# A change to a kernel

A Trainium2 kernel in raw Bass for eight cores. Each change is traced through the code before it is run; then its result is given, and at the end why.

## The inputs

The reference program's inputs, by name, type and shape, before any split over the cores:

~~~text
x: float32 [8, 64, 256]
ctx_768: float32 [8, 1601, 192]
L0_xattn_Wq: float32 [256, 1024]
L0_xattn_Wk: float32 [192, 1024]
L0_xattn_Wv: float32 [192, 1024]
L0_xattn_Wo: float32 [1024, 256]
L0_xattn_bo: float32 [256]
L0_attn_norm_w: float32 [256]
L0_attn_x_proj_w: float32 [144, 256]
L0_attn_dt_proj_w: float32 [256, 16]
L0_attn_dt_proj_b: float32 [256]
L0_attn_A_log: float32 [256, 64]
L0_attn_D: float32 [256]
L0_attn_out_proj_w: float32 [256, 256]
L0_ffn_weight: float32 [256, 256]
L0_ffn_bias: float32 [256]
~~~

## The kernel

This version passes the check below. Parts that the changes do not touch are left out, as marked.

~~~python
from contextlib import ExitStack
import numpy as np
import concourse.bass as bass
import concourse.mybir as mybir
F32 = mybir.dt.float32
F32R = mybir.dt.float32r
I32 = mybir.dt.int32
ALU = mybir.AluOpType
ACT = mybir.ActivationFunctionType
AX = mybir.AxisListType
P = 128
NCORES = 8
NQ, DM = 64, 256
NK, DC = 1601, 192
HEADS, DH = 16, 64
INNER = HEADS * DH
PAIRS = INNER // P
DT = DC - P
STATE, RANK = 64, 16
LN_EPS, RMS_EPS = 1e-5, 1e-6
FP6_MAX, FP6_BLOCK, SCALE_FLOOR = 7.5, 32, 1e-30
ROUND = 1.5 * 2.0 ** 23
KT = -(-NK // P)
KLAST = NK - (KT - 1) * P
NKP = NK + NK % 2
NG = 4
GROUPS = [(-(-KT * g // NG), -(-KT * (g + 1) // NG) - -(-KT * g // NG)) for g in range(NG)]
CHUNKS = [(k * P, min(n * P, NK - k * P)) for k, n in GROUPS]
RH, RW = DC + 2, 2 * DC + 2
PARTS = [(0, 32), (32, 32)]
NP = len(PARTS)
LAST = NP - 1
TILES = HEADS * NQ // P
TILE_PART = [p for p, (_, n) in enumerate(PARTS) for _ in range(HEADS * n // P)]
FIRST_TILE = [HEADS * q0 // P for q0, _ in PARTS]
LAST_TILE = [HEADS * (q0 + n) // P - 1 for q0, n in PARTS]
HEADS_IN = [P // n for _, n in PARTS]
RUNS = []
# ... lines 39 to 43 left out
NS = [512 // n for _, n in PARTS]
SG = [STATE // s for s in NS]
NCH = [2 * s for s in SG]
CH0 = [sum(NCH[:p]) for p in range(NP)]
BC_LOADS = 2
NLAST = PARTS[LAST][1]
K3 = 3 * NLAST
QGROUPS = HEADS // 4
EARLY_Q = -(-HEADS_IN[0] // 4)
Q_BATCHES = [(0, EARLY_Q), (EARLY_Q, EARLY_Q + 1), (EARLY_Q + 1, QGROUPS)]
WARM_UP = 11
PT_BUFS = 4
def tile_groups_needed(t):
    p = TILE_PART[t]
    return -(-HEADS_IN[p] * (t - FIRST_TILE[p] + 1) // 4)
STAGES = {"project": [24], "rc_rep": [24], "b_low": [24], "rs": [25], "dt_bias": [26],
          "dt": [27], "dtx": [27], "dta": [28, 28, 28, 28, 29, 30, 30, 31], "b_diag": [28, 28, 28, 28],
          "dtx_cols": [28], "dtx_low": [28], "decay": [29, 29, 30, 30, 31], "u": [29], "scan": [30]}
POOL_BY_TURNS = [f"{name} {i}" for i in range(4) for name in ("dta", "b_diag")]
TIMETABLE = [(step, k, i, name) for k, (name, at) in enumerate(STAGES.items()) for i, step in enumerate(at)]
TIMETABLE = sorted((step, POOL_BY_TURNS.index(f"{name} {i}") if f"{name} {i}" in POOL_BY_TURNS else -1 if k < 7 else 99, k, i, name)
                   for step, k, i, name in TIMETABLE)
WDT_STEP, XB_STEP = 13, 9
LATE_QK = {4 + k: EARLY_Q + 1 + k for k in range(QGROUPS - EARLY_Q - 1)}
WO_STEPS, OP_STEP = (6, 9), 14
FWQ_STEPS = [step for step in range(7, 4 * TILES) if step % 4 != 2]
def at_step(step):
    return [(0, name, i) for when, _, _, i, name in TIMETABLE if when == step]
def misc_turns():
    turns = []
    for step in range(4 * TILES):
        t, c = step // 4, step % 4
        if t >= 2 and c == 2:
            turns.append(("o", t - 2))
        if t >= 2 and c == 3:
            turns += [("ao", t - 2), ("out", t - 2)]
        for name, when in (("wdt", WDT_STEP), ("xb", XB_STEP), ("project", STAGES["project"][0])):
            if step == when:
                turns.append((name, 0))
    return turns + [("o", TILES - 2), ("ao", TILES - 2), ("out", TILES - 2), ("out", TILES - 1)]
MISC_TURNS = misc_turns()
def dta_on_act(p, i):
    return p == LAST and i in (6, 7)
def dta_on_pool(p, i):
    return not dta_on_act(p, i)
def gate_on_dve(p, i):
    return p == LAST and i >= 4
def chunks_done(where, p, i, yes):
    n = sum(where(pp, ii) == yes for pp in range(p) for ii in range(NCH[pp]))
    return n + sum(where(p, ii) == yes for ii in range(i + 1))
def key_rows(kt):
    return P if kt < KT - 1 else KLAST
def build_program():
    nc = bass.Bass("TRN2", target_bir_lowering=False)
    def din(name, shape):
        return nc.dram_tensor(name, shape, F32, kind="ExternalInput").ap()
# ... lines 100 to 107 left out
    out_d = nc.dram_tensor("out", [NQ, DM], F32, kind="ExternalOutput").ap()
    bc_scratch = nc.dram_tensor("bc_scratch", [P * NQ], F32, kind="Internal").ap()
    es = ExitStack()
    def sb(name, shape, dt=F32):
        return es.enter_context(nc.sbuf_tensor(name, shape, dt))
    def sem(name):
        return es.enter_context(nc.semaphore(name))
# ... lines 115 to 123 left out
    norm_c, dtb_c, D_c = cols[:, 0:2], cols[:, 2:4], cols[:, 4:6]
# ... lines 125 to 142 left out
    NMAX = max(n for _, n in PARTS)
# ... lines 144 to 148 left out
    bc = [sb("bc" + i, [P, n]) for i, n in per_part]
    zdt0 = sb("zdt_part0", [P, 2, PARTS[0][1]])
    sp = [sb("sp" + i, [P, 2, n]) for i, n in per_part]
    dt_ = [sb("dt" + i, [P, 2, n]) for i, n in per_part]
# ... lines 153 to 157 left out
    decay_buf = [sb(f"decay{p}", [P, 2 * STATE * n]) for p, (_, n) in enumerate(PARTS)]
    state_buf = [sb(f"state{p}", [P, 2 * STATE * n]) for p, (_, n) in enumerate(PARTS)]
    bcr_buf = sb("bcr", [P, 2 * STATE * NMAX])
    def scan_view(bufs, p):
        return bufs[p][:].rearrange("p (h s q) -> p h s q", h=2, s=STATE)
    dA = [scan_view(decay_buf, p) for p in range(NP)]
    hs = [scan_view(state_buf, p) for p in range(NP)]
    after_pv = rows[0:K3, :, :].rearrange("p k d -> p (k d)")
    spare = state_buf[LAST]
    b_diag = [[v.rearrange("p (s q) -> p s q", q=NLAST) for v in both] for both in (
        [q[0:K3, k, 0:512] for q in (qpH, qpL) for k in range(2)],
        [after_pv[:, 512 * g:512 * (g + 1)] for g in range(SG[LAST])])]
    b_split = [qpL[0:K3, 0, 512:512 + STATE], after_pv[:, 2048:2048 + STATE]]
    dtx_cols = [qpH[0:K3, 0, 512:512 + 2 * P], after_pv[:, 2112:2112 + 2 * P]]
    rc3, dtx = ([v.rearrange("p (h r q) -> p h r q", h=2, r=3) for v in both] for both in (
        (spare[:, 512:512 + 2 * K3], oraw[:, 2 * STATE:2 * STATE + 2 * K3]),
        (spare[:, 1024:1024 + 2 * K3], prob[:, 1024:1024 + 2 * K3])))
    seed = oraw[:, 0:2 * STATE].rearrange("p (h s) -> p h s", h=2)
    bcr = [(ct[:].bitcast(F32) if p == LAST else bcr_buf)[:, 0:2 * STATE * n].rearrange("p (w s q) -> p w s q", w=2, s=STATE)
           for p, (_, n) in enumerate(PARTS)]
    HW = DM // 2
    fq = [prob[:, HW * i:HW * (i + 1)] for i in range(5)]
    fscale, finv = (sb(n, [P, HW // FP6_BLOCK]) for n in ("fscale", "finv"))
    fsq = prob[:, HW * 5:HW * 6]
    fsum, fve, flog, fguess, fnew = (sb(n, [P, 1]) for n in ("fsum", "fve", "flog", "fguess", "fnew"))
    fqT = sb("fqT", [P, 2, NQ])
    out_sb, out_mean = xb, sb("out_mean", [NQ, 1])
    st, mv, ve0 = sb("st", [NQ, 6]), sb("mv", [NQ, 2]), sb("ve0", [NQ, 1])
    x0log, x0guess, x0rs = (sb(n, [NQ, 1]) for n in ("x0log", "x0guess", "x0rs"))
    xst, xmv = sb("xst", [NQ, 6]), sb("xmv", [NQ, 2])
    wq = decay_buf[0][:, 0:2048].rearrange("p (j k c) -> p j k c", j=QGROUPS, k=2)
    wk = decay_buf[1][:, 0:2048].rearrange("p (j m c) -> p j m c", j=QGROUPS, m=2)
    ctA, ctB = state_buf[0][:, 0:NK], state_buf[1][:, 0:NK]
    raw = bcr_buf[:, 0:KT * DC].rearrange("p (k d) -> p k d", k=KT)
    qd = bcr_buf[:, KT * DC:KT * DC + INNER].rearrange("p (m c) -> p m c", m=PAIRS)
    xp_dt, dtwT = (bcr_buf[0:RANK, KT * DC + INNER + DM * k:KT * DC + INNER + DM * k + DM] for k in range(2))
    fw_tmp = [decay_buf[1][:, 2048 + 2 * DM * i:2048 + 2 * DM * (i + 1)] for i in range(4)]
    bank = [es.enter_context(nc.psum_tensor(f"bank{i}", [P, 512], F32)) for i in range(8)]
    o_bank, misc = bank[6], bank[7]
    Q_BANK, QP_BANK = [bank[4], bank[5], bank[4]], [bank[6 + j % 2] for j in range(QGROUPS)]
    bc_ps = [(bank[0] if p == LAST else misc)[:, 0:n] for p, (_, n) in enumerate(PARTS)]
    z_ps = [(bank[2] if p == LAST else misc)[:, n:3 * n].rearrange("p (h q) -> p h q", h=2) for p, (_, n) in enumerate(PARTS)]
    ms_ps = [misc[:, 3 * n:4 * n] for _, n in PARTS]
    bT_ps = [bank[5][0:K3, 0:STATE] if p == LAST else misc[0:K3, P:P + STATE] for p in range(NP)]
    dtxT_ps = [(bank[0] if p == LAST else misc)[0:K3, 2 * P:4 * P] for p in range(NP)]
    def ps_pair(b, k):
        return b[:, P + 2 * NLAST * k:P + 2 * NLAST * (k + 1)].rearrange("p (h q) -> p h q", h=2)
    rguess1 = ps_pair(misc, 0)
    xw1, xD1 = (ps_pair(bank[0], k) for k in range(2))
    red_ps = [[bank[2 * h][:, 0:256] if p == LAST else bank[1][:, 256 * h:256 * h + 256] for h in range(2)] for p in range(NP)]
    fw_ps, c_ps, out_ps, var_ps, fT_ps = bank[3], bank[4], bank[5], bank[6], bank[1]
    mean_ps = bank[0][0:NQ, 3 * P:3 * P + 1]
    u_ps = [[misc if i == 0 else bank[3] if i % 2 else bank[6] for i in range(NCH[0])],
            [(misc, bank[6], bank[3])[i % 3] for i in range(NCH[LAST])]]
    s_x, s_xb, s_vec = sem("x_loaded"), sem("residual_loaded"), sem("vectors_loaded")
    s_wq = [sem(f"wq_loaded{j}") for j in range(QGROUPS)]
    s_wk = [sem(f"wk_loaded{j}") for j in range(QGROUPS)]
    s_ct = [sem(f"ctx_columns_loaded{c}") for c in range(NG)]
    s_raw = [sem(f"ctx_rows_loaded{g}") for g in range(NG)]
    s_wv, s_wo, s_small, s_fw = (sem(n) for n in ("wv_loaded", "wo_loaded", "small_weights_loaded", "ffn_weight_loaded"))
    s_id0, s_ident, s_const, s_cleared = sem("ident_cleared"), sem("ident_ready"), sem("constants_ready"), sem("constants_cleared")
    s_ve, s_guess, s_x0 = sem("x_variance"), sem("x_rsqrt_guess"), sem("x_normalized")
    s_x0T, s_xT0 = sem("x_transposed"), sem("x_columns_ready")
    s_q, s_qdA, s_qdD = sem("q_summed"), sem("q_low_placed"), sem("q_high_placed")
    s_qp, s_qpH, s_qpL = sem("qprime_summed"), sem("qprime_high"), sem("qprime_low")
    s_ctH, s_ctL, s_ctTh, s_ctT = sem("ctx_high"), sem("ctx_low"), sem("ctx_tail_high"), sem("ctx_tail")
    s_rowH, s_rowL = sem("rows_high"), sem("rows_low")
    s_wdt_mm = sem("dt_weight_summed")
    s_expA, s_negA = sem("exp_a_log"), sem("neg_a")
# ... lines 227 to 233 left out
    s_misc, s_last_oT, s_last_ao = sem("misc_bank_read"), sem("last_oT_copied"), sem("last_ao_copied")
    s_op, s_sq, s_bcp, s_ms, s_zp, s_var, s_var1, s_rsq = (sem(n) for n in (
        "out_projected", "squared", "bc_projected", "mean_square", "dt_projected", "variances", "rms_variance", "rsqrt_guess"))
    s_bc, s_bcst, s_sp = (sem(n) for n in (
        "bc_ready", "bc_stored", "softplus_log"))
    s_z, s_xD, s_dt, s_dtx = ([sem(f"{n}_part{p}") for p in range(NP)] for n in ("dt_folded", "skip_ready", "dt_ready", "dt_x_ready"))
    s_cr = [[sem(f"c_loaded{p}_{k}") for k in range(BC_LOADS)] for p in range(NP)]
    s_decay0 = sem("first_decays_cleared")
    s_dtaP, s_dA, s_dAx = sem("dta_ready_pool"), sem("decay_ready"), sem("state_decay_ready")
    s_rc3 = sem("residual_repeated")
    s_bT, s_bH, s_bL = sem("b_transposed"), sem("b_high"), sem("b_low")
    s_bd, s_xwA = sem("b_spread"), sem("scaled_residual_ready")
    s_dxT, s_dxH, s_dxL = sem("dtx_transposed"), sem("dtx_high"), sem("dtx_low")
    s_seed0, s_seed1, s_seed, s_u = sem("seed_exponent"), sem("seed_decay"), sem("seed_ready"), sem("u_summed")
    s_scan = [sem(f"scan_done_part{p}") for p in range(NP)]
# ... lines 249 to 254 left out
    s_dch, s_ach, s_pch = sem("dve_step"), sem("act_step"), sem("pool_step")
    def wait(eng, s, value):
        if value > 0:
            eng.wait_ge(s, value)
    def linker(eng, s):
        count = [0]
        def mark(ins):
            count[0] += 1
            ins.then_inc(s, 1)
        def sync():
            eng.wait_ge(s, count[0])
        def link(ins):
            mark(ins)
            sync()
        return mark, sync, link
    def chunk(p, i):
        h, g = i // SG[p], i % SG[p]
        return h, g, slice(g * NS[p], (g + 1) * NS[p])
    def tokens(p):
        return slice(PARTS[p][0], PARTS[p][0] + PARTS[p][1])
    def dta_done(p, i):
        return s_dtaP, chunks_done(dta_on_pool, p, i, True)
    def gate_done(p, i):
        on = gate_on_dve(p, i)
        return (s_gD if on else s_gP), chunks_done(gate_on_dve, p, i, on)
    def pt_of(t, g):
        return bank[4 + g % 2] if t < TILES - 1 or g < 2 else bank[g - 2]
    def oT_of(t):
        return misc if t < TILES - 1 else bank[4]
    def o_of(t):
        return o_bank if t < TILES - 1 else bank[2]
    def ao_of(t):
        return misc if t < TILES - 1 else bank[5]
    act_states = [NS[LAST] * i + k for i in range(NCH[LAST]) if dta_on_act(LAST, i) for k in range(NS[LAST])]
    ACT_STATES = [act_states[3 * i:3 * i + 3] if i < 5 else act_states[15:] for i in range(6)]
    def decay_done(p, i):
        if dta_on_act(p, i):
            return s_dAx, act_states.index(NS[p] * i + NS[p] - 1) + 1
        return s_dA, sum(not dta_on_act(pp, ii) for pp in range(p + 1) for ii in range(NCH[pp] if pp < p else i + 1))
    def misc_turn(name, k):
        return MISC_TURNS.index((name, k))
    def qprime_columns(q, j, run):
        p0, count, n = run
        c0 = HEADS * PARTS[p0][0]
        return q[:, :, c0:c0 + HEADS * n * count].rearrange("p k (r c) -> p k r c", r=count)[:, :, :, 4 * n * j:4 * n * (j + 1)]
    def qprime_bank(j, run):
        p0, count, n = run
        c0 = 4 * PARTS[p0][0]
        return QP_BANK[j][:].rearrange("p (k c) -> p k c", k=2)[:, :, c0:c0 + 4 * n * count].rearrange(
            "p k (r c) -> p k r c", r=count)
    def dta(eng, p, i):
        h, g, s = chunk(p, i)
        n = PARTS[p][1] - 1
        return eng.tensor_tensor(dA[p][:, h, s, 1:], dt_[p][:, h, 1:].unsqueeze(1).broadcast_to([P, NS[p], n]),
                                 negA[:, h, s].unsqueeze(2).broadcast_to([P, NS[p], n]), ALU.mult)
    def b_spread(eng, p, g):
        s = slice(g * NS[p], (g + 1) * NS[p])
        return eng.tensor_tensor(b_diag[p][g], b_split[p][:, s].bitcast(F32).unsqueeze(2).broadcast_to([K3, NS[p], NLAST]),
                                 same_token[:].unsqueeze(1).broadcast_to([K3, NS[p], NLAST]), ALU.mult)
    def by_block(v):
        return v.rearrange("p (k e) -> p k e", e=FP6_BLOCK)
    def spread(v, p):
        return v.unsqueeze(1).broadcast_to([P, 2, PARTS[p][1]])
    QUANT_OPS = 13
# ... lines 319 to 351 left out
    with es, nc.Block() as block:
        @block.sync
        def _(sp_):
            sp_.dma_start(x0[:], x_d).then_inc(s_x, 16)
            def load_q(j):
                sp_.dma_start(wq[:, j], wq_d[j]).then_inc(s_wq[j], 16)
                sp_.dma_start(wk[:, j], wk_d[j]).then_inc(s_wk[j], 16)
            def load_columns(c):
                c0, n = CHUNKS[c]
                sp_.dma_start(ctA[:, c0:c0 + n], ctxT_d[0:P, c0:c0 + n]).then_inc(s_ct[c], 16)
                sp_.dma_start(ctB[:, c0:c0 + n], ctxT_d[P:P + 2 * DT, c0:c0 + n]).then_inc(s_ct[c], 16)
            def load_rows(g):
                k0, n = GROUPS[g]
                full = n if k0 + n < KT else n - 1
                src = ctx_d[k0 * P:(k0 + full) * P, :].rearrange("(k p) d -> p k d", k=full)
                sp_.dma_start(raw[:, k0:k0 + full, :], src).then_inc(s_raw[g], 16)
                if full < n:
                    sp_.dma_start(raw[0:KLAST, KT - 1, :], ctx_d[(KT - 1) * P:NK, :]).then_inc(s_raw[g], 16)
# ... lines 370 to 387 left out
            for p, (q0, n) in enumerate(PARTS):
                sp_.wait_ge(s_bc, p + 1)
                mine = bc_scratch[P * q0:P * (q0 + n)]
                sp_.dma_start(mine.rearrange("(s q) -> s q", q=n)[STATE:P], bc[p][STATE:P, :]).then_inc(s_bcst, 16)
                sp_.wait_ge(s_rowL, NG)
                sp_.wait_ge(s_qp, QGROUPS)
# ... lines 394 to 405 left out
        def _(pool):
# ... lines 407 to 440 left out
            link(pool.tensor_tensor(same_token[:], ident[0:K3, 0:NLAST], ident[0:K3, NLAST:2 * NLAST], ALU.add))
            pool.tensor_tensor(same_token[:], same_token[:], ident[0:K3, 2 * NLAST:K3], ALU.add).then_inc(s_const, 1)
            half = PAIRS // len(WO_STEPS)
            for k in range(len(WO_STEPS)):
# ... lines 445 to 448 left out
            pool.wait_ge(s_wmean, len(WO_STEPS) + 2)
            pool.tensor_tensor(opc[:], opT[:], op_mean[:].unsqueeze(2).broadcast_to([P, 2, DM]), ALU.subtract).then_inc(s_opc, 1)
            def tail(p, name, i):
                n = PARTS[p][1]
                rs0, rs1 = rs[p][:, 0, :], rs[p][:, 1, :]
                if name == "project":
                    pool.wait_ge(s_qpL, QGROUPS * len(RUNS))
                    pool.wait_ge(s_ctL, NG)
                    pool.memset(dA[0][:, :, :, 0], 0.0).then_inc(s_decay0, 1)
                    pool.wait_ge(s_sq, 1)
                    pool.tensor_tensor(xw0[:], rc[:, :, tokens(p)], norm_c[:].unsqueeze(2).broadcast_to([P, 2, n]), ALU.mult)
                    mark(pool.tensor_tensor(xD[p][:], rc[:, :, tokens(p)], D_c[:].unsqueeze(2).broadcast_to([P, 2, n]), ALU.mult))
                if name == "rs":
                    tmp, out, guess, v = rnew[:, :, 0:n], rs[p][:], rguess[:, :, 0:n], ve[:, :, 0:n]
                    pool.wait_ge(s_rsq, 1)
                    link(pool.tensor_tensor(tmp, guess, guess, ALU.mult))
                    link(pool.tensor_tensor(tmp, tmp, v, ALU.mult))
                    link(pool.tensor_scalar(tmp, tmp, -0.5, 1.5, ALU.mult, ALU.add))
                    link(pool.tensor_tensor(out, tmp, guess, ALU.mult))
                if name == "dt_bias":
                    pool.wait_ge(s_misc, misc_turn("project", p) + 1)
                    link(pool.tensor_tensor(zdt0[:], zdt0[:], spread(rs1, p), ALU.mult))
                    pool.tensor_tensor(zdt0[:], zdt0[:], dtb_c[:].unsqueeze(2).broadcast_to([P, 2, n]), ALU.add).then_inc(s_z[p], 1)
                    mark(pool.tensor_tensor(wsq0[:], rs1, rs1, ALU.mult))
                    link(pool.tensor_tensor(rms0[:], ve[:, 1, 0:n], rs1, ALU.mult))
                    mark(pool.tensor_tensor(xw0[:], xw0[:], spread(wsq0[:], p), ALU.mult))
                    link(pool.tensor_tensor(rms0[:], rms0[:], rs0, ALU.mult))
                    pool.tensor_tensor(xD[p][:], xD[p][:], spread(rms0[:], p), ALU.mult).then_inc(s_xD[p], 1)
                if name == "dt":
                    pool.wait_ge(s_sp, 1)
                    pool.tensor_tensor(dt_[p][:], dt_[p][:], sp[p][:], ALU.add).then_inc(s_dt[p], 1)
                if name == "dtx":
                    pool.wait_ge(s_dt[p], 1)
                    sync()
                    pool.tensor_tensor(dtx[p], xw0[:].unsqueeze(2).broadcast_to([P, 2, 3, n]),
                                       dt_[p][:].unsqueeze(2).broadcast_to([P, 2, 3, n]), ALU.mult).then_inc(s_dtx[p], 1)
                if name in ("dta", "gate"):
                    h, g, s = chunk(p, i)
                if name == "b_diag":
                    pool.wait_ge(s_const, 2)
                    pool.wait_ge(s_bL, p + 1)
                    b_spread(pool, p, i).then_inc(s_bd, 1)
                if name == "seed_decay":
                    pool.wait_ge(s_o, TILES)
                    pool.wait_ge(s_dt[p], 1)
                    pool.wait_ge(s_negA, 1)
                    pool.tensor_tensor(seed, dt_[p][:, :, 0:1].broadcast_to([P, 2, STATE]), negA[:], ALU.mult).then_inc(s_seed0, 1)
                if name == "seed":
                    pool.wait_ge(s_seed1, 1)
                    pool.wait_ge(s_scan[p - 1], SG[p - 1] * (i + 1))
                    pool.tensor_tensor(seed[:, i], seed[:, i], hs[p - 1][:, i, :, PARTS[p - 1][1] - 1], ALU.mult).then_inc(s_seed, 1)
                if name == "dta" and dta_on_pool(p, i):
                    pool.wait_ge(s_dt[p], 1)
                    pool.wait_ge(s_negA, 1)
                    dta(pool, p, i).then_inc(s_dtaP, 1)
                if name == "gate":
                    pool.wait_ge(s_scan[p], i + 1)
                    pool.wait_ge(s_cr[p][g * BC_LOADS // SG[p]], 16)
                    pool.tensor_tensor(dA[p][:, h, s], hs[p][:, h, s], bcr[p][:, 1, s, :], ALU.mult).then_inc(s_gP, 1)
# ... lines 508 to 531 left out
        def _(act):
# ... lines 533 to 537 left out
            act.wait_ge(s_x0T, 1)
            act.activation(xT0[:].rearrange("p h q -> p (h q)"), bank[5][:, 0:2 * NQ], ACT.Copy).then_inc(s_xT0, 1)
            def place_q(batch):
                b, (j0, j1) = Q_BANK[batch], Q_BATCHES[batch]
                act.wait_ge(s_q, j1)
                act.wait_ge(s_cleared, 1)
                act.activation(qd[0:DH, 2 * j0:2 * j1, 0:NQ],
                               b[0:DH, 0:P * (j1 - j0)].rearrange("p (m q) -> p m q", q=NQ),
                               ACT.Copy, scale=DH ** -0.5).then_inc(s_qdA, j1 - j0)
            def qprime_high(j):
                act.wait_ge(s_qp, j + 1)
                for run in RUNS:
                    act.activation(qprime_columns(qpH, j, run), qprime_bank(j, run), ACT.Copy).then_inc(s_qpH, 1)
            def columns_tail(c):
                c0, n = CHUNKS[c]
                act.wait_ge(s_ct[c], 32)
                act.activation(ctT[:, c0:c0 + n], ctB[:, c0:c0 + n], ACT.Copy).then_inc(s_ctTh, 1)
            def rows_high(g):
                k0, n = GROUPS[g]
                full = n if k0 + n < KT else n - 1
                act.wait_ge(s_raw[g], 16 * (1 + (full < n)))
                last = act.activation(rows[:, k0:k0 + full, 0:DC], raw[:, k0:k0 + full, :], ACT.Copy)
                if full < n:
                    last = act.activation(rows[0:KLAST, KT - 1, 0:DC], raw[0:KLAST, KT - 1, :], ACT.Copy)
                last.then_inc(s_rowH, 1)
            def exp_of_chunk(t, c):
                c0, n = CHUNKS[c]
                act.wait_ge(s_nmax, t + 1)
                wait(act, s_pt, NG * (t - 1) + c + 1)
                act.activation(prob[:, c0:c0 + n], bank[c][:, 0:n], ACT.Exp,
                               bias=nmax[:, t % 2:t % 2 + 1]).then_inc(s_exp, 1)
            def high_of_group(t, g):
                k0, n = GROUPS[g]
                i = NG * t + g
                act.wait_ge(s_pt, i + 1)
                wait(act, s_pv, i + 1 - PT_BUFS)
                act.activation(ptH[i % PT_BUFS][:, 0:n, :], pt_of(t, g)[:, 0:n * P].rearrange("p (n q) -> p n q", n=n),
                               ACT.Copy).then_inc(s_ptH, 1)
            def copy_o(t):
                act.wait_ge(s_pv, NG * (t + 1))
                wait(act, s_o, t)
                act.activation(oraw[:], o_bank[:, 0:RW], ACT.Copy).then_inc(s_oraw, 1)
            def copy_oT(t):
                act.wait_ge(s_oT, t + 1)
                act.activation(oT[:, 0, :], oT_of(t)[:, 0:P], ACT.Copy)
                act.activation(oT[0:DT, 1, :], oT_of(t)[0:DT, P:2 * P], ACT.Copy).then_inc(
                    s_misc if t < TILES - 1 else s_last_oT, 1)
            def copy_ao(t):
                p = TILE_PART[t]
                m0 = (t - FIRST_TILE[p]) * HEADS_IN[p] // 2
                act.wait_ge(s_ao, t + 1)
                act.activation(ao[:, m0:m0 + HEADS_IN[p] // 2, tokens(p)],
                               ao_of(t)[:, 0:DH].rearrange("p (m q) -> p m q", q=PARTS[p][1]), ACT.Copy).then_inc(
                                   s_misc if t < TILES - 1 else s_last_ao, 1)
            def act_decays(batch):
                act.wait_ge(s_dt[LAST], 1)
                act.wait_ge(s_negA, 1)
                for k in ACT_STATES[batch]:
                    h, g, s = chunk(LAST, k // NS[LAST])
                    s0 = s.start + k % NS[LAST]
                    act.activation(dA[LAST][:, h, s0, 1:], dt_[LAST][:, h, 1:], ACT.Exp,
                                   scale=negA[:, h, s0:s0 + 1]).then_inc(s_dAx, 1)
            def tail(p, name, i):
                n = PARTS[p][1]
                x = rc[:, :, tokens(p)]
                if name == "rc_rep":
                    if p < LAST:
                        act.wait_ge(s_sq, 1)
                        act.wait_ge(s_ctT, NG)
                    act.activation(rc3[p], x.unsqueeze(2).broadcast_to([P, 2, 3, n]), ACT.Copy).then_inc(s_rc3, 1)
                if name == "square":
                    act.wait_ge(s_misc, misc_turn("out", LAST_TILE[p]) + 1)
                    act.activation(sq[:, :, 0:n], x, ACT.Square).then_inc(s_sq, 1)
                if name == "rsqrt":
                    act.wait_ge(s_var, p + 1)
                    guess = rguess1 if p == LAST else rguess[:, :, 0:n]
                    link(act.activation(rlog[:, :, 0:n], ve[:, :, 0:n], ACT.Ln))
                    act.activation(guess, rlog[:, :, 0:n], ACT.Exp, scale=-0.5).then_inc(s_rsq, 1)
                if name == "scale":
                    act.wait_ge(s_bc, NP)
                    for scaled, by in ((xw1, norm_c), (xD1, D_c)):
                        for h in range(2):
                            act.activation(scaled[:, h], rc[:, h, tokens(p)], ACT.Copy, scale=by[:, h:h + 1]).then_inc(s_xwA, 1)
                if name == "softplus":
                    act.wait_ge(s_z[p], 1)
                    z = z_ps[p] if p == LAST else zdt0[:]
                    link(act.activation(sp[p][:], z, ACT.Abs))
                    if p < LAST:
                        act.activation(dt_[p][:], z, ACT.Relu)
                    link(act.activation(sp[p][:], sp[p][:], ACT.Exp, scale=-1.0))
                    act.activation(sp[p][:], sp[p][:], ACT.Ln, bias=one_c[:]).then_inc(s_sp, 1)
                if name == "b_high":
                    act.wait_ge(s_bT, p + 1)
                    if p < LAST:
                        act.wait_ge(s_var, p + 1)
                    if p == LAST:
                        act.wait_ge(s_pv, NG * TILES)
                    act.activation(b_split[p], bT_ps[p], ACT.Copy).then_inc(s_bH, 1)
                if name == "seed_decay":
                    act.wait_ge(s_seed0, 1)
                    act.activation(seed, seed, ACT.Exp).then_inc(s_seed1, 1)
                if name == "dtx_low":
                    act.wait_ge(s_dxT, p + 1)
                    act.activation(dtx_cols[p], dtxT_ps[p], ACT.Copy).then_inc(s_dxH, 1)
                if name == "decay" and not dta_on_act(p, i):
                    h, g, s = chunk(p, i)
                    act.wait_ge(*dta_done(p, i))
                    act.activation(dA[p][:, h, s, 1:], dA[p][:, h, s, 1:], ACT.Exp).then_inc(s_dA, 1)
                if name == "fw":
                    act.wait_ge(s_fwT, 1)
                    act.activation(wdT[:].rearrange("p h d -> p (h d)"), fw_ps[:], ACT.Copy).then_inc(s_wdT, 1)
                if name == "ffn_quant":
                    act.wait_ge(s_fv, 1)
                    act.activation(fsq[:], c_ps[:, 0:HW], ACT.Square, accum_out=fsum[:]).then_inc(s_fss, 1)
                    act.wait_ge(s_fve, 1)
                    link(act.activation(flog[:], fve[:], ACT.Ln))
                    act.activation(fguess[:], flog[:], ACT.Exp, scale=-0.5).then_inc(s_frsq, 1)
                if name == "ffn_transpose":
                    act.wait_ge(s_fT, 1)
                    act.activation(fqT[:].rearrange("p h q -> p (h q)"), fT_ps[:, 0:P], ACT.Copy).then_inc(s_fqT, 1)
# ... lines 658 to 663 left out
            for t in range(TILES):
                for c in range(NG):
# ... lines 666 to 721 left out
                    if step == XB_STEP:
                        act.wait_ge(s_xbt, 1)
                        act.activation(xbT[:].rearrange("p h q -> p (h q)"), misc[:, 0:2 * NQ], ACT.Copy).then_inc(s_misc, 1)
            for c in range(1, NG):
                exp_of_chunk(TILES - 1, c)
# ... lines 727 to 750 left out
        def _(dve):
# ... lines 752 to 754 left out
            link(dve.bn_aggr(mv[:], st[:]))
            dve.tensor_scalar(ve0[:], mv[:, 1:2], LN_EPS, None, ALU.add).then_inc(s_ve, 1)
            dve.wait_ge(s_guess, 1)
            def newton(tmp, out, guess, v):
                link(dve.scalar_tensor_tensor(tmp, guess, -0.5, v, ALU.mult, ALU.mult))
                link(dve.tensor_tensor(tmp, tmp, guess, ALU.mult))
                link(dve.scalar_tensor_tensor(out, tmp, 1.5, guess, ALU.add, ALU.mult))
            newton(x0rs[:], x0rs[:], x0guess[:], ve0[:])
            dve.tensor_scalar(x0[:], x0[:], mv[:, 0:1], x0rs[:], ALU.subtract, ALU.mult).then_inc(s_x0, 1)
            def place_q(batch):
                b, (j0, j1) = Q_BANK[batch], Q_BATCHES[batch]
                dve.wait_ge(s_q, j1)
                dve.wait_ge(s_cleared, 1)
                dve.tensor_scalar(qd[DH:P, 2 * j0:2 * j1, NQ:P],
                                  b[DH:P, 0:P * (j1 - j0)].rearrange("p (m q) -> p m q", q=NQ),
                                  DH ** -0.5, None, ALU.mult).then_inc(s_qdD, j1 - j0)
            def qprime_low(j):
                dve.wait_ge(s_qpH, (j + 1) * len(RUNS))
                for run in RUNS:
                    dve.tensor_tensor(qprime_columns(qpL, j, run), qprime_bank(j, run),
                                      qprime_columns(qpH, j, run).bitcast(F32), ALU.subtract).then_inc(s_qpL, 1)
            def columns(c):
                c0, n = CHUNKS[c]
                dve.wait_ge(s_ct[c], 32)
                dve.tensor_copy(ctH[:, c0:c0 + n], ctA[:, c0:c0 + n]).then_inc(s_ctH, 1)
                dve.wait_ge(s_ctH, c + 1)
                dve.tensor_tensor(ctL[:, c0:c0 + n], ctA[:, c0:c0 + n], ctH[:, c0:c0 + n].bitcast(F32),
                                  ALU.subtract).then_inc(s_ctL, 1)
            def chunk_max(t, c):
                _, n = CHUNKS[c]
                dve.wait_ge(s_scores, NG * t + c + 1)
                ins = dve.tensor_reduce(cmax[:, t % 2, c:c + 1], bank[c][:, 0:n], AX.X, ALU.max)
                if c == NG - 1:
                    link(ins)
                    wait(dve, s_exp, NG * (t - 1))
                    dve.tensor_reduce(nmax[:, t % 2:t % 2 + 1], cmax[:, t % 2, :], AX.X, ALU.max,
                                      negate=True).then_inc(s_nmax, 1)
            def low_of_group(t, g):
                k0, n = GROUPS[g]
                i = NG * t + g
                dve.wait_ge(s_ptH, i + 1)
                dve.tensor_tensor(ptL[i % PT_BUFS][:, 0:n, :], pt_of(t, g)[:, 0:n * P].rearrange("p (n q) -> p n q", n=n),
                                  ptH[i % PT_BUFS][:, 0:n, :].bitcast(F32), ALU.subtract).then_inc(s_ptL, 1)
            def normalize_o(t, k):
# ... lines 799 to 808 left out
                if k == 2:
                    dve.wait_ge(s_norm, 2 * t + 2)
                    wait(dve, s_oT, t)
                    dve.scalar_tensor_tensor(osb[:], o[:, 0:DC], rinv[:], olow[:], ALU.mult, ALU.add).then_inc(s_o, 1)
            def add_out(t):
                p = TILE_PART[t]
                n, x = PARTS[p][1], rc[:, :, tokens(p)]
                if t == 0:
                    dve.wait_ge(s_misc, misc_turn("xb", 0) + 1)
                dve.wait_ge(s_op, t + 1)
                before = xbT[:, :, tokens(p)] if t == FIRST_TILE[p] else x
                dve.tensor_tensor(x, misc[:, 0:2 * n].rearrange("p (h q) -> p h q", h=2), before, ALU.add).then_inc(s_misc, 1)
                if t == LAST_TILE[0]:
                    dve.wait_ge(s_misc, misc_turn("out", t) + 1)
                    dve.tensor_tensor(sq[:, :, 0:n], x, x, ALU.mult).then_inc(s_sq, 1)
            def fw_step(k):
                if k == 0:
                    dve.wait_ge(s_fw, 16)
                    dve.wait_ge(s_qp, QGROUPS)
                    dve.wait_ge(s_cleared, 1)
                else:
                    dve.wait_ge(s_fwq, k)
                quantize_op(dve, k, fw[:], *fw_tmp, fw_scale[:], fw_inv[:], fw[:]).then_inc(s_fwq, 1)
            def tail(p, name, i):
                n = PARTS[p][1]
                tok = tokens(p)
                rs0, rs1 = rs[p][:, 0, :], rs[p][:, 1, :]
                if name == "project":
                    dve.wait_ge(s_bcp, p + 1)
                    if p < LAST:
                        dve.wait_ge(s_zp, p + 1)
                    dve.tensor_copy(bc[p][STATE:P, :], bc_ps[p][STATE:P, :]).then_inc(s_bc, 1)
                    dve.wait_ge(s_ms, p + 1)
                    if p == LAST:
                        dve.wait_ge(s_dt[0], 1)
                    dve.tensor_scalar(ve[:, 1, 0:n], ms_ps[p], 1.0 + RMS_EPS, RMS_EPS * LN_EPS, ALU.mult, ALU.add).then_inc(s_var1, 1)
                    dve.tensor_scalar(ve[:, 0, 0:n], ms_ps[p], LN_EPS, None, ALU.add).then_inc(s_var, 1)
                if name == "b_low":
                    low = slice(2 * NLAST, K3)
                    dve.wait_ge(s_bH, p + 1)
                    dve.tensor_tensor(b_split[p][low], bT_ps[p][low], b_split[p][low].bitcast(F32), ALU.subtract).then_inc(s_bL, 1)
                    if p < LAST:
                        dve.tensor_copy(zdt0[:], z_ps[p]).then_inc(s_misc, 1)
                if name == "rs" and p == LAST:
                    dve.wait_ge(s_rsq, p + 1)
                    dve.wait_ge(s_var, p + 1)
                    dve.wait_ge(s_var1, p + 1)
                    newton(rnew[:, :, 0:n], rs[p][:], rguess1, ve[:, :, 0:n])
                if name == "dt_bias" and p == LAST:
                    dve.wait_ge(s_zp, p + 1)
                    link(dve.tensor_tensor(z_ps[p], z_ps[p], spread(rs1, p), ALU.mult))
                    dve.tensor_tensor(z_ps[p], z_ps[p], dtb_c[:].unsqueeze(2).broadcast_to([P, 2, n]), ALU.add).then_inc(s_z[p], 1)
                    dve.wait_ge(s_xwA, 4)
                    mark(dve.tensor_tensor(xw1, xw1, spread(rs1, p), ALU.mult))
                    link(dve.tensor_tensor(xD1, xD1, spread(ve[:, 1, 0:n], p), ALU.mult))
                    mark(dve.tensor_tensor(xw1, xw1, spread(rs1, p), ALU.mult))
                    link(dve.tensor_tensor(xD1, xD1, spread(rs1, p), ALU.mult))
                    dve.tensor_tensor(xD[p][:], xD1, spread(rs0, p), ALU.mult).then_inc(s_xD[p], 1)
                if name == "dt" and p == LAST:
                    dve.wait_ge(s_sp, p + 1)
                    dve.wait_ge(s_z[p], 1)
                    dve.scalar_tensor_tensor(dt_[p][:], z_ps[p], 0.0, sp[p][:], ALU.max, ALU.add).then_inc(s_dt[p], 1)
                if name == "dtx" and p == LAST:
                    dve.wait_ge(s_dt[p], 1)
                    sync()
                    dve.tensor_tensor(dtx[p], xw1.unsqueeze(2).broadcast_to([P, 2, 3, n]),
                                      dt_[p][:].unsqueeze(2).broadcast_to([P, 2, 3, n]), ALU.mult).then_inc(s_dtx[p], 1)
                if name in ("scan", "gate"):
                    h, g, s = chunk(p, i)
                if name == "dtx_low":
                    low = slice(NLAST, 2 * NLAST)
                    dve.wait_ge(s_dxH, p + 1)
                    dve.tensor_tensor(dtx_cols[p][low], dtxT_ps[p][low], dtx_cols[p][low].bitcast(F32), ALU.subtract).then_inc(s_dxL, 1)
                if name == "scan":
                    dve.wait_ge(*decay_done(p, i))
                    if i == 0:
                        dve.wait_ge(s_decay0, p + 1)
                    dve.wait_ge(s_u, CH0[p] + i + 1)
                    flat = hs[p][:, h, s, :].rearrange("p s q -> p (s q)")
                    dve.tensor_tensor_scan(out=flat, data0=dA[p][:, h, s, :].rearrange("p s q -> p (s q)"), data1=u_ps[p][i][:],
                                           initial=0.0, op0=ALU.mult, op1=ALU.add).then_inc(s_scan[p], 1)
                if name == "gate":
                    dve.wait_ge(s_scan[p], i + 1)
                    dve.wait_ge(s_cr[p][g * BC_LOADS // SG[p]], 16)
                    dve.tensor_tensor(dA[p][:, h, s], hs[p][:, h, s], bcr[p][:, 1, s, :], ALU.mult).then_inc(s_gD, 1)
                if name == "bank":
                    dve.wait_ge(s_red, 2 * p + (i + 1 if p == LAST else 2))
                    mark(dve.tensor_reduce(ysum[p][:, i, :], red_ps[p][i].rearrange("p (k q) -> p q k", q=n), AX.X, ALU.add))
                if name == "mean":
                    dve.wait_ge(s_mean, 1)
                    mark(dve.tensor_tensor(out_mean[:], mean_ps, xmv[:, 0:1], ALU.add))
                if name == "y":
                    sync()
                    dve.tensor_tensor(yT[:, :, tok], ysum[p][:], spread(rs1, p), ALU.mult).then_inc(s_y, 1)
                if name == "ffn_quant":
                    def q(k):
                        return quantize_op(dve, k, c_ps[:, 0:HW], fq[0], fq[1], fq[2], fq[3], fscale[:], finv[:], fq[4], fnew[:])
# ... lines 906 to 915 left out
                    dve.wait_ge(s_fvar, 1)
                    dve.tensor_scalar(fve[:], var_ps[:, 0:1], LN_EPS, None, ALU.add).then_inc(s_fve, 1)
                    sync()
                    mark(q(7))
# ... lines 920 to 929 left out
                if name == "ffn_out":
                    dve.wait_ge(s_fo, 1)
                    dve.scalar_tensor_tensor(out_sb[:], out_ps[0:NQ, 0:DM], out_mean[:], bias_r[:], ALU.add, ALU.add).then_inc(s_sum, 1)
            place_q(0)
            for c in range(NG // 2):
# ... lines 935 to 940 left out
            for t in range(TILES):
                for c in range(NG):
# ... lines 943 to 962 left out
                    if step == XB_STEP - 2:
                        dve.wait_ge(s_xb, 16)
                        dve.wait_ge(s_vec, 16 * 3)
                        link(dve.tensor_tensor(xb[:], xb[:], bo_r[:], ALU.add))
                        link(dve.bn_stats(xst[:], xb[:]))
                        link(dve.bn_aggr(xmv[:], xst[:]))
# ... lines 969 to 973 left out
                    if step in FWQ_STEPS[:QUANT_OPS]:
                        fw_step(FWQ_STEPS.index(step))
                    for p, name, i in at_step(step):
                        tail(p, name, i)
            tail(0, "scan", 1)
            low_of_group(TILES - 1, 0)
            low_of_group(TILES - 1, 1)
            for k in range(3):
                normalize_o(TILES - 2, k)
            low_of_group(TILES - 1, 2)
            low_of_group(TILES - 1, 3)
            tail(0, "scan", 2)
            tail(0, "scan", 3)
            for k in range(3):
                normalize_o(TILES - 1, k)
            tail(0, "scan", 4)
            add_out(TILES - 2)
            add_out(TILES - 1)
            tail(0, "scan", 5)
            for name in ("project", "b_low", "rs", "dt_bias", "dt", "dtx"):
                tail(LAST, name, 0)
            tail(0, "scan", 6)
            tail(LAST, "dtx_low", 0)
            tail(LAST, "scan", 0)
            tail(0, "scan", 7)
            tail(LAST, "scan", 1)
            tail(LAST, "scan", 2)
            tail(LAST, "scan", 3)
            tail(LAST, "scan", 4)
            tail(LAST, "mean", 0)
            for i in range(5, 8):
                tail(LAST, "scan", i)
            for i in range(4, 8):
                tail(LAST, "gate", i)
            for i in range(2):
                tail(0, "bank", i)
            tail(0, "y", 0)
            for i in range(2):
                tail(LAST, "bank", i)
            tail(LAST, "y", 0)
            tail(LAST, "ffn_quant", 0)
            tail(LAST, "ffn_out", 0)
        @block.tensor
        def _(pe):
            pe.wait_ge(s_ident, 1)
            for _ in range(WARM_UP):
                pe.matmul(misc[:, 0:P], ident[:], ident[:], start=True, stop=True)
            pe.wait_ge(s_x0, 1)
            for k in range(2):
                last = pe.transpose(bank[5][:, NQ * k:NQ * k + NQ], x0[:, P * k:P * k + P], ident[0:NQ, 0:NQ])
            last.then_inc(s_x0T, 1)
            pe.wait_ge(s_xT0, 1)
            def project_q(batch):
                b, (j0, j1) = Q_BANK[batch], Q_BATCHES[batch]
                for j in range(j0, j1):
                    pe.wait_ge(s_wq[j], 16)
                    for m in range(2):
                        c = P * (j - j0) + NQ * m
                        o = b[:, c:c + NQ]
                        pe.matmul(o, wq[:, j, 0, P * m:P * m + P], xT0[:, 0, :], start=True, stop=False)
                        last = pe.matmul(o, wq[:, j, 1, P * m:P * m + P], xT0[:, 1, :], start=False, stop=True)
                last.then_inc(s_q, j1 - j0)
# ... lines 1036 to 1050 left out
            def scores(t, c):
# ... lines 1052 to 1062 left out
                H, L = ([q[:, k, P * t:P * t + P] for k in range(2)] for q in (qpH, qpL))
# ... lines 1064 to 1074 left out
            def transpose_group(t, g):
                k0, n = GROUPS[g]
                pe.wait_ge(s_exp, NG * t + g + 1)
                if t < TILES - 1 or g < 2:
                    wait(pe, s_ptL, NG * t + g - 1)
                for k in range(n):
                    m = key_rows(k0 + k)
                    last = pe.transpose(pt_of(t, g)[0:m, k * P:k * P + P], prob[:, (k0 + k) * P:(k0 + k) * P + m], ident[:])
                last.then_inc(s_pt, 1)
# ... lines 1084 to 1104 left out
            def transpose_o(t):
                pe.wait_ge(s_o, t + 1)
                if t < TILES - 1:
                    wait(pe, s_misc, misc_turn("o", t))
                if t == TILES - 3:
                    pe.wait_ge(s_scan[0], 1)
                pe.transpose(oT_of(t)[:, 0:P], osb[:, 0:P], ident[:])
                pe.transpose(oT_of(t)[0:DT, P:2 * P], osb[:, P:DC], ident[:]).then_inc(s_oT, 1)
# ... lines 1113 to 1122 left out
                def head(k):
                    c = ((t - FIRST_TILE[p]) * HEADS_IN[p] + k) * DH
                    o = ao_of(t)[DH * (k % 2):DH * (k % 2) + DH, n * (k // 2):n * (k // 2) + n]
                    return slice(c, c + DH), o, slice(n * k, n * k + n)
# ... lines 1127 to 1146 left out
            def tail(p, name, i):
                n = PARTS[p][1]
                tok = tokens(p)
                if name == "project":
# ... lines 1151 to 1153 left out
                    for k in range(2):
                        last = pe.matmul(bc_ps[p][STATE:P, :], xpT[:, k, STATE:P], rc[:, k, tok], start=k == 0, stop=k == 1)
                    last.then_inc(s_bcp, 1)
                    pe.wait_ge(s_sq, p + 1)
                    for k in range(2):
# ... lines 1159 to 1180 left out
                if name == "rows":
                    pe.wait_ge(s_bL, NP)
                    for h in range(2):
                        pe.matmul(c_ps[NQ * h:NQ * h + NQ, 0:HW], rc[:, h, :], ident[:], start=True, stop=False)
                        pe.matmul(out_ps[0:NQ, HW * h:HW * h + HW], rc[:, h, :], ident[:], start=h == 0, stop=False)
                if name == "mean":
                    pe.wait_ge(s_dxL, NP)
                    for m in range(PAIRS):
                        last = pe.matmul(mean_ps, ao[:, m, :], wo_mean[:, m:m + 1], start=m == 0, stop=m == PAIRS - 1)
# ... lines 1190 to 1217 left out
                if name == "reduce":
# ... lines 1219 to 1223 left out
                    if p == LAST and i == half[0]:
                        pe.wait_ge(s_dtx[p], 1)
                        pe.wait_ge(s_dxL, NP)
                    pe.wait_ge(*gate_done(p, i))
                    for s0 in range(s.start, s.stop, per):
# ... lines 1229 to 1235 left out
                if name == "y_proj":
                    pe.wait_ge(s_opc, 1)
                    pe.wait_ge(s_y, NP)
                    for h in range(2):
                        for f in range(2):
# ... lines 1241 to 1358 left out
    def halves(w):
        w = np.asarray(w)
        return w.reshape(2, P, -1).transpose(1, 0, 2)
# ... lines 1362 to 1387 left out
~~~

## The check

Each version is built for the chip and then run in the instruction-level simulator with its race detector on. The run must end, and the outputs must be finite and agree with the reference within bounds. A version can fail by a data race, a semaphore race, a deadlock, NaN or inf, wrong values, a read of memory that it has not written, or a refusal by the build. The simulator fills memory that was never written with NaN and refuses most reads of bytes that still belong to an earlier tile. The race detector takes semaphore waits and drains, with what follows from them, as order. Queue order serves between TensorE's matmuls and transposes, except in the row-tile case below; on another engine it does not order a compute instruction's write after an earlier compute instruction's read, whatever the distance. It also counts as data races, when nothing orders them, two engines on one PSUM bank and 32-partition quadrant, reads included; two matmuls from different row tiles of one tiling mode into one bank and quadrant; and two Pool instructions in which different Q7 cores both read or both write the same 16 partitions, the cores being counted from each operand's start partition. A wait on an engine's compute instruction covers its earlier compute instructions. Most reads of SBUF or PSUM bytes last written under another tensor's name are refused, padding included.

## Change 1, to the kernel above

~~~diff
--- before.py
+++ after.py
@@ -202,7 +202,7 @@
     dtxT_ps = [(bank[0] if p == LAST else misc)[0:K3, 2 * P:4 * P] for p in range(NP)]
     def ps_pair(b, k):
         return b[:, P + 2 * NLAST * k:P + 2 * NLAST * (k + 1)].rearrange("p (h q) -> p h q", h=2)
-    rguess1 = ps_pair(misc, 0)
+    rguess1, zabs1 = (ps_pair(misc, k) for k in range(2))
     xw1, xD1 = (ps_pair(bank[0], k) for k in range(2))
     red_ps = [[bank[2 * h][:, 0:256] if p == LAST else bank[1][:, 256 * h:256 * h + 256] for h in range(2)] for p in range(NP)]
     fw_ps, c_ps, out_ps, var_ps, fT_ps = bank[3], bank[4], bank[5], bank[6], bank[1]
@@ -620,10 +620,13 @@
                             act.activation(scaled[:, h], rc[:, h, tokens(p)], ACT.Copy, scale=by[:, h:h + 1]).then_inc(s_xwA, 1)
                 if name == "softplus":
                     act.wait_ge(s_z[p], 1)
-                    z = z_ps[p] if p == LAST else zdt0[:]
-                    link(act.activation(sp[p][:], z, ACT.Abs))
-                    if p < LAST:
-                        act.activation(dt_[p][:], z, ACT.Relu)
+                    if p == LAST:
+                        for h in range(2):
+                            mark(act.activation(sp[p][:, h], zabs1[:, h], ACT.Abs, bias=dtb_c[:, h:h + 1]))
+                        sync()
+                    else:
+                        link(act.activation(sp[p][:], zdt0[:], ACT.Abs))
+                        act.activation(dt_[p][:], zdt0[:], ACT.Relu)
                     link(act.activation(sp[p][:], sp[p][:], ACT.Exp, scale=-1.0))
                     act.activation(sp[p][:], sp[p][:], ACT.Ln, bias=one_c[:]).then_inc(s_sp, 1)
                 if name == "b_high":
@@ -834,15 +837,18 @@
                 tok = tokens(p)
                 rs0, rs1 = rs[p][:, 0, :], rs[p][:, 1, :]
                 if name == "project":
-                    dve.wait_ge(s_bcp, p + 1)
                     if p < LAST:
+                        dve.wait_ge(s_bcp, p + 1)
                         dve.wait_ge(s_zp, p + 1)
-                    dve.tensor_copy(bc[p][STATE:P, :], bc_ps[p][STATE:P, :]).then_inc(s_bc, 1)
+                        dve.tensor_copy(bc[p][STATE:P, :], bc_ps[p][STATE:P, :]).then_inc(s_bc, 1)
                     dve.wait_ge(s_ms, p + 1)
                     if p == LAST:
                         dve.wait_ge(s_dt[0], 1)
                     dve.tensor_scalar(ve[:, 1, 0:n], ms_ps[p], 1.0 + RMS_EPS, RMS_EPS * LN_EPS, ALU.mult, ALU.add).then_inc(s_var1, 1)
                     dve.tensor_scalar(ve[:, 0, 0:n], ms_ps[p], LN_EPS, None, ALU.add).then_inc(s_var, 1)
+                    if p == LAST:
+                        dve.wait_ge(s_bcp, p + 1)
+                        dve.tensor_copy(bc[p][STATE:P, :], bc_ps[p][STATE:P, :]).then_inc(s_bc, 1)
                 if name == "b_low":
                     low = slice(2 * NLAST, K3)
                     dve.wait_ge(s_bH, p + 1)
@@ -856,17 +862,18 @@
                     newton(rnew[:, :, 0:n], rs[p][:], rguess1, ve[:, :, 0:n])
                 if name == "dt_bias" and p == LAST:
                     dve.wait_ge(s_zp, p + 1)
-                    link(dve.tensor_tensor(z_ps[p], z_ps[p], spread(rs1, p), ALU.mult))
-                    dve.tensor_tensor(z_ps[p], z_ps[p], dtb_c[:].unsqueeze(2).broadcast_to([P, 2, n]), ALU.add).then_inc(s_z[p], 1)
+                    dve.tensor_tensor(zabs1, z_ps[p], spread(rs1, p), ALU.mult).then_inc(s_z[p], 1)
+                    mark(dve.tensor_tensor(z_ps[p], z_ps[p], spread(rs1, p), ALU.mult))
                     dve.wait_ge(s_xwA, 4)
-                    mark(dve.tensor_tensor(xw1, xw1, spread(rs1, p), ALU.mult))
+                    link(dve.tensor_tensor(xw1, xw1, spread(rs1, p), ALU.mult))
+                    mark(dve.tensor_tensor(z_ps[p], z_ps[p], dtb_c[:].unsqueeze(2).broadcast_to([P, 2, n]), ALU.add))
+                    link(dve.tensor_tensor(xw1, xw1, spread(rs1, p), ALU.mult))
+                if name == "skip":
                     link(dve.tensor_tensor(xD1, xD1, spread(ve[:, 1, 0:n], p), ALU.mult))
-                    mark(dve.tensor_tensor(xw1, xw1, spread(rs1, p), ALU.mult))
                     link(dve.tensor_tensor(xD1, xD1, spread(rs1, p), ALU.mult))
                     dve.tensor_tensor(xD[p][:], xD1, spread(rs0, p), ALU.mult).then_inc(s_xD[p], 1)
                 if name == "dt" and p == LAST:
                     dve.wait_ge(s_sp, p + 1)
-                    dve.wait_ge(s_z[p], 1)
                     dve.scalar_tensor_tensor(dt_[p][:], z_ps[p], 0.0, sp[p][:], ALU.max, ALU.add).then_inc(s_dt[p], 1)
                 if name == "dtx" and p == LAST:
                     dve.wait_ge(s_dt[p], 1)
@@ -992,8 +999,9 @@
             tail(0, "scan", 5)
             for name in ("project", "b_low", "rs", "dt_bias", "dt", "dtx"):
                 tail(LAST, name, 0)
+            tail(LAST, "skip", 0)
+            tail(LAST, "dtx_low", 0)
             tail(0, "scan", 6)
-            tail(LAST, "dtx_low", 0)
             tail(LAST, "scan", 0)
             tail(0, "scan", 7)
             tail(LAST, "scan", 1)
~~~

### Trace

1. The diff in order.
 - Views: `rguess1, zabs1` are pairs 0 and 1 of `misc`. The new view is misc columns 192:256, since P=128 and NLAST=32.
 - ACT `softplus`: for LAST it now reads `zabs1` twice, with bias `dtb_c[:, h:h + 1]`. Part 0 keeps Abs and Relu on `zdt0`.
 - DVE `project`: for LAST the `s_bcp` wait and the `bc` copy (bank 0) move behind the two `ve` writes. `s_bc`, `s_var1` and `s_var` are involved.
 - DVE `dt_bias`: a new product goes into `zabs1` with `s_z`. A marked in-place product on `z_ps` (bank 2) follows, the bias add comes later, and the `xw1` steps are linked.
 - DVE `skip`: new, holds the `xD1` steps (bank 0) and `s_xD`.
 - DVE `dt`: `wait_ge(s_z[p], 1)` is removed.
 - Order on DVE: `skip` runs after `dtx`, and `dtx_low` of LAST runs before `scan 6` of part 0.

2. Do the misc columns collide? `ms_ps` is misc 96:128, `rguess1` is 128:192, `zabs1` is 192:256, and `dtxT_ps[0]` is 256:512. The bytes are disjoint among these. `u_ps[0][0]` and `u_ps[1][0]`, [3], [6] take all of misc. Part 0's chunk 0 is consumed by `tail(0, "scan", ...)` long before. LAST chunk 0 needs `dtx_cols[LAST]`, whose low rows come with `s_dxL` from `dtx_low`. In DVE order that follows `dt`, which waits on `s_sp` 2 and so on ACT's reads of `zabs1`. The u waits are left out; the data dependence points to an order, but the line is not visible.

3. Is `zabs1` written before ACT reads it? DVE writes it with `.then_inc(s_z[p], 1)`, and ACT does `act.wait_ge(s_z[p], 1)`. Same names and bytes, written as F32, 4-byte words in PSUM. While ACT reads misc, DVE goes on to bank 2 and bank 0, so the two do not meet in misc. Newton's reads of `rguess1` are linked and done. This closes.

4. Are the operands legal? `zabs1 = z_ps * rs1` has one PSUM input and one SBUF input; the Trainium skill's PSUM page allows at most one PSUM tensor input to a VectorE instruction. The ACT bias is a [128,1] SBUF pointer, which ScalarE takes. Abs(z*rs1 + bias) equals the former value, and `dt` still takes max(z_ps,0) after the add. The formula agrees.

5. `project` reordered: DVE waits `s_ms` 2, writes `ve` twice, then waits `s_bcp` 2. PE issues bc before ms (`last.then_inc(s_bcp, 1)` stands ahead of `pe.wait_ge(s_sq, p + 1)`), so no cycle arises from the later wait. ACT `rsqrt` waits `s_var` 2 and writes misc; DVE's misc reads are complete by then, and the bc copy reads bank 0. ACT `scale` waits `s_bc` 2 before writing bank 0. The moved read is still ordered ahead of that write.

6. Now `dt_bias`, instruction by instruction, with n=32:
 a. `dve.tensor_tensor(zabs1, z_ps[p], spread(rs1, p), ALU.mult).then_inc(s_z[p], 1)` reads bank 2 columns 32:96.
 b. `mark(dve.tensor_tensor(z_ps[p], z_ps[p], spread(rs1, p), ALU.mult))` writes bank 2 columns 32:96.
 Does anything on DVE wait between a and b? `s_z[1]` becomes 1 when a completes, but no DVE wait on it stands there. `mark` only counts and increments `s_dch`; it does not wait. The last `sync` was in newton's final `link`, before a. The next wait is `dve.wait_ge(s_xwA, 4)`, after b. So b's write of `z_ps` follows a's read of the same bytes with queue order alone. The check states that on an engine other than TensorE queue order does not order a write after an earlier read, whatever the distance. This is a data race, and it is present on every schedule. The removed form had a `link` on a single in-place product, so no earlier reader of `z_ps` existed there.

7. The rest of `dt_bias`: first `link(xw1)` waits the whole `s_dch` count, so b is complete before the marked bias add. The second `link(xw1)` covers that add. Hence `dt` reads a finished `z_ps` despite the removed `s_z` wait. The two `xw1` products are separated by the first link. These places hold.

8. `skip` against PE: `dtx` ends with `.then_inc(s_dtx[p], 1)`, and then `skip` reads and writes `xD1`, bank 0 columns 192:256, all four quadrants. `dtxT_ps[LAST]` is bank 0, partitions 0:96, columns 256:512. PE's transposition of `dtx[LAST]` needs `s_dtx[1]`. Formerly that increment covered the `xD1` work, which was earlier on DVE; now it does not. Could `dtx_low`, waiting on `s_dxH`, hold PE back? No: it waits for PE, not the reverse. Unless PE waits on `s_xD[1]` ahead of the transposes, PE writes and DVE accesses bank 0 in quadrants 0 to 2 together, a PSUM bank conflict. The PE waits there (in `tail`) are left out, so this stays probable rather than proved. ACT's `dtx_low` copy reads bank 0 after `s_dxT` and would meet the same skip accesses. The Trainium skill's PSUM page says different addresses in one bank and quadrant still collide.

9. Does moving `dtx_low` ahead of `scan 6` deadlock? It waits `s_dxH` 2 from ACT, which needs `s_dxT` 2 from PE. PE might first issue u for part 0 chunks 6 and 7 in bank 6 and bank 3, held by earlier scans. Chunk 6 (bank 6) needs the reader of `u_ps[0][4]`, and chunk 7 (bank 3) needs scan 5; both precede `dtx_low` on DVE. If PE issued LAST's transposes only after something depending on scan 6, it would stop; that order is left out. Nothing visible forms a cycle.

10. Is `xD[LAST]` ready for its users? `s_xD[1]` is still incremented once, before the LAST scans, so no count changes. Inside `skip` each step is linked to the next, and `ve` and `rs` are complete.

11. Weighing: the certain fault is step 6, an in-place write of `z_ps[LAST]` after an unguarded read of the same bytes on the Vector engine. The likely second is step 8, bank 0 shared by PE or ACT and the moved skip. Both are data races, and the first occurs earlier. Values would probably be correct, and no deadlock or refusal is visible. The forecast is that the race detector stops this version.

Verdict before the run: it fails with a data race (chance of passing: 4 in 100).

### Result

The version failed with a data race.

~~~text
PsumBankConflict: PSUM bank conflict (core 0): PE WRITE(bank0) and the earlier DVE WRITE(bank0) both use PSUM bank 0, partitions 0-31, and nothing orders them: the earlier instruction is DVE instruction #172 and engine PE is only synchronized with DVE instructions through #171.
Prior Instruction I-1107 : DVE TensorTensor out=[dt.float32@bank0_set+192:[[512, 128], [1, 64]]] in=[dt.float32@bank0_set+192:[[512, 128], [1, 64]], dt.float32@ve_set+32:[[64, 128], [0, 2], [1, 32]]] op=AluOpType.mult  update:S[dve_step]++1
Current Instruction I-2150 :  PE Matmult out=[dt.float32@bank0_set+256:[[512, 96], [1, 128]]] in=[dt.float32@ident_set:[[128, 128], [1, 128]], dt.float32@prob_set+1024:[[1601, 128], [1, 96]]] start_tensor_calc=True stop_tensor_calc=True is_transpose=True tile_size=(128, 128) tile_position=(0, 0) 
~~~

## Trying a fix

Step 8 found it: DVE #172, I-1107, is the first `xD1` product of `skip`; PE's I-2150 is a transpose of `dtx[LAST]` into bank 0. `s_dtx[1]` covers DVE only through #171. The patch also guards step 6's in-place write, which this message does not report.

~~~diff
--- before.py
+++ after.py
@@ -864,4 +864,5 @@
                     dve.wait_ge(s_zp, p + 1)
                     dve.tensor_tensor(zabs1, z_ps[p], spread(rs1, p), ALU.mult).then_inc(s_z[p], 1)
+                    dve.wait_ge(s_z[p], 1)
                     mark(dve.tensor_tensor(z_ps[p], z_ps[p], spread(rs1, p), ALU.mult))
                     dve.wait_ge(s_xwA, 4)
@@ -998,7 +999,6 @@
             add_out(TILES - 1)
             tail(0, "scan", 5)
-            for name in ("project", "b_low", "rs", "dt_bias", "dt", "dtx"):
+            for name in ("project", "b_low", "rs", "dt_bias", "skip", "dt", "dtx"):
                 tail(LAST, name, 0)
-            tail(LAST, "skip", 0)
             tail(LAST, "dtx_low", 0)
             tail(0, "scan", 6)
~~~

With `skip` ahead of `dt`, the wait for `s_dtx[1]` covers all three `xD1` instructions before PE or ACT touches the transposed columns of bank 0. The new `s_z[1]` wait is met by the `zabs1` product just ahead of it, so it cannot deadlock, and no count changes. What remains is a hidden conflict around the reordered `dtx_low`, whose PE and ACT order is partly left out. A pass is likely. Chance of passing: 86 in 100.

The patched version passed the check.

The run confirms that `skip` ahead of `dt` ends the bank 0 conflict; the patched version was not run on a chip. The move cures the fault but gives up issuing `dtx` before the `xD1` work. The `s_z[1]` wait is not proven necessary, as no run tested either hunk alone. That PE's order comes from `s_dtx[1]` was a guess at left-out waits. A PE wait on `s_xD[1]` before the transposes would likely serve too.

## Why change 1 failed

The rule is in the check and in the Trainium skill's PSUM page: two engines on one bank and quadrant, with nothing to order them, can collide even at different addresses. Before the change the `xD1` products stood in `dt_bias`, ahead of `dtx`, so a PE wait that covered `dtx` covered them too.

On a chip an overlap raises `PSUM_COLLISION`, and a colliding VectorE write is mostly dropped. Whether the two overlap in time was not run.

The trace in hindsight. The outcome was forecast rightly, but on the wrong lead: step 6 led, while the fault reported was step 8's, called only probable. Step 6, "This is a data race, and it is present on every schedule": the failing run reported nothing at these two products, although both stand before `skip` on DVE, so the claim is not borne out. Why it stayed silent is not shown, and the patched version does not test it, since a wait now stands between them. Step 11, "the first occurs earlier": the reported fault is step 8's pair. Step 8 rested on PE waits left out in `tail`; the message settles that they did not cover `skip`. Step 9's doubt about `dtx_low` before `scan 6` closes too: the patched version keeps that order and passed.

To carry over. When PSUM work is moved behind the instruction whose increment another engine waits on, check whether that engine's next access falls in the same bank and 32-partition quadrant, even in other columns.
